# A change to a kernel

A Trainium2 kernel in raw Bass. Each change is traced through the code before it is run; then its result is given, and at the end why.

## The inputs

From the reference program:

~~~python
kernel_name = 'mk_recurrent_d2_jaxref_r8_d0f701'
~~~

The reference program's inputs, by name, type and shape:

~~~text
L0_attn_q: float32 [2, 1024, 256]
L0_attn_Wq: float32 [256, 2048]
L0_attn_bq: float32 [2048]
L0_attn_Wk: float32 [256, 128]
L0_attn_bk: float32 [128]
L0_attn_Wv: float32 [256, 128]
L0_attn_bv: float32 [128]
L0_attn_Wo: float32 [2048, 256]
L0_attn_bo: float32 [256]
L0_ffn_router_weight: float32 [64, 256]
L0_ffn_e_bias: float32 [64]
L0_ffn_w_gate: float32 [64, 256, 88]
L0_ffn_w_up: float32 [64, 256, 88]
L0_ffn_w_down: float32 [64, 88, 256]
L0_ffn_sh_gate: float32 [256, 88]
L0_ffn_sh_up: float32 [256, 88]
L0_ffn_sh_down: float32 [88, 256]
L1_attn_weight_qkv: float32 [384, 256]
L1_attn_weight_proj: float32 [256, 256]
L1_ffn_w_fc: float32 [1024, 256]
L1_ffn_w_proj: float32 [256, 1024]
~~~

## The kernel

This version passes the check below. Parts that the changes do not touch are left out, as marked.

~~~python
from contextlib import ExitStack
import concourse.bass as bass
from concourse import mybir
F32 = mybir.dt.float32
F16 = mybir.dt.float16
I32 = mybir.dt.int32
ACT = mybir.ActivationFunctionType
ALU = mybir.AluOpType
AX = mybir.AxisListType
P = 128
BATCH, SEQ, D = 2, 1024, 256
NTOK = BATCH * SEQ
# ... lines 13 to 15 left out
NE, FF, TOPK, GROUPS, TOPG = 64, 88, 8, 8, 4
# ... lines 17 to 24 left out
QB = 128.0
# ... lines 26 to 29 left out
BIG, SENTINEL = 3.0e38, -3.0e38
# ... lines 31 to 42 left out
NP = NT // 2
GT = 2
PREP = 11
ORDER = [p + NP * i for p in range(NP) for i in range(2)]
# ... lines 47 to 51 left out
LATE_STEPS = [(i, step) for i in range(NT - LATE, NT) for step in range(STEPS)]
NEWTON, ROW_STEPS = 11, 8
RSQRT_SEED = 1597463007.0
WSCALE = 256.0
def build(nc, q, Wk, bk, Wv, bv, Wo, bo, rw, eb, wg, wu, wd, sg, su, sd, wqkv, wpo, wfc, wpj, out):
# ... lines 57 to 63 left out
    with ExitStack() as ctx:
        def sb(name, shape, dt=F32):
            return ctx.enter_context(nc.sbuf_tensor(name, shape, dt))
        def sem(name):
            return ctx.enter_context(nc.semaphore(name))
        two = [ctx.enter_context(nc.psum_tensor(f"two{i}", [P, 1024], F32)) for i in range(4)]
        def bk_(i):
            return two[i // 2][:, (i % 2) * 512:(i % 2) * 512 + 512]
# ... lines 72 to 164 left out
        hi16 = [l1(512).bitcast(F16) for _ in range(GT)]
# ... lines 166 to 174 left out
        att = l1(GT * D).rearrange("p (s n) -> p s n", s=2)
        tg = [l1(GT * D).rearrange("p (s d) -> p s d", s=2) for _ in range(2)]
        tz = l1(GT * D).rearrange("p (q d) -> p q d", q=GT)
        zu = l1(GT * D).rearrange("p (q d) -> p q d", q=GT)
        W = sb("W", [P, 8192])
        hot_b = W[:, :].bitcast(F16).rearrange("p (b t e) -> p b t e", b=SB, t=NT)
        wgu = [W[:, 704 * r:704 * r + 704].rearrange("p (e m k f) -> p e m k f", e=WG, m=2, k=KH) for r in range(WR)]
        wdn = [W[0:FF, 2112 + 512 * r:2624 + 512 * r].rearrange("p (e n) -> p e n", e=WG) for r in range(WR)]
        xg = [W[:, 3648 + 320 * r:3968 + 320 * r] for r in range(XR)]
        xgT = [W[:, 5888 + 256 * r:6144 + 256 * r].rearrange("p (k n) -> p k n", k=KH) for r in range(2)]
        hT = [W[0:FF, 6400 + 128 * r:6528 + 128 * r] for r in range(2)]
        eth = [W[0:FF, 6656 + 128 * r:6784 + 128 * r] for r in range(2)]
        ea = [W[0:FF, 6912 + 128 * r:7040 + 128 * r] for r in range(2)]
        ysb = [W[:, 7168 + 256 * r:7424 + 256 * r] for r in range(YS)]
        hid = [W[:, 2048 * i:2048 * i + 2048].rearrange("p (q f) -> p q f", q=GT) for i in range(2)]
        sq = [W[:, 4096 + FF1 * i:4096 + FF1 * i + FF1] for i in range(GT)]
        attT = W[:, 6144:6144 + GT * D].rearrange("p (s k n) -> p s k n", s=2, k=KH)
        st1 = sb("st1", [P, GT, 6])
        mv1 = sb("mv1", [P, GT, 2])
        amax, qscale, hsum, nmean, ssq, hscale, hbias, tmpc = [
            sb(n, [P, GT]) for n in ("amax", "qscale", "hsum", "nmean", "ssq", "hscale", "hbias", "tmpc")]
        kvscale, fcscale, zhalf = [[sb(f"{n}{i}", [P, GT]) for i in range(2)] for n in ("kvscale", "fcscale", "zhalf")]
        gwc = sb("gwc", [P, 2])
        nv, ny, nt2 = [sb(n, [P, 4 * GT]) for n in ("nv", "ny", "nt2")]
        ni = sb("ni", [P, 4 * GT], I32)
        dif, td = [sb(n, [P, NH1]) for n in ("dif", "td")]
        ld_x = [sem(f"ld_x{c}") for c in range(4)]
        ld_w0 = sem("ld_w0")
        ld_w1 = sem("ld_w1")
        ld_wo = sem("ld_wo")
        ld_w2 = sem("ld_w2")
        ld_sh = sem("ld_sh")
        ld_e = [sem(f"ld_e{r}") for r in range(WR)]
        consts = sem("consts")
        pool_seq = sem("pool_seq")
        wos_done = sem("wos_done")
        dve = sem("dve_seq")
        act = sem("act_seq")
        ln1_var, ln1_std, xn_ready, xn_stored, w_ready, w_stored = [sem(n) for n in (
            "ln1_var", "ln1_std", "xn_ready", "xn_stored", "w_ready", "w_stored")]
        rwT_ps, rwT_ready, xT_ps, xT_ready, logits_ps, tanh_ready, bks_ready = [sem(n) for n in (
            "rwT_ps", "rwT_ready", "xT_ps", "xT_ready", "logits_ps", "tanh_ready", "bks_ready")]
        kv_ps, kv_ready, vt_ps, v_ready, gsum_ready, gw_ps, gw_ready, tern_ready, prep_ps, prep_ready, prep_lo = [sem(n) for n in (
            "kv_ps", "kv_ready", "vt_ps", "v_ready", "gsum_ready", "gw_ps", "gw_ready", "tern_ready", "prep_ps", "prep_ready", "prep_lo")]
        sel_ready, pos_ps, hot_a_ready, tid_ready, hot_ready, slot_ps, slotR_ready, slot_out, slot_in, idx_ps, idxE_ready = [
            sem(n) for n in ("sel_ready", "pos_ps", "hot_a_ready", "tid_ready", "hot_ready", "slot_ps", "slotR_ready", "slot_out", "slot_in",
                             "idx_ps", "idxE_ready")]
        sgu_ps, stanh_ready, shT_ready, sdn_ps, sy_ready, acc_init = [sem(n) for n in (
            "sgu_ps", "stanh_ready", "shT_ready", "sdn_ps", "sy_ready", "acc_init")]
        xg_ld = [sem(f"xg_ld{r}") for r in range(XR)]
        xgT_ps, xgT_ready, gu_ps, gtanh_ready, hT_ready, y_ps, y_ready = [sem(n) for n in (
            "xgT_ps", "xgT_ready", "gu_ps", "gtanh_ready", "hT_ready", "y_ps", "y_ready")]
        y_added = [sem(f"y_added{i}") for i in range(2)]
        acc_ld = [sem(f"acc_ld{i}") for i in range(NP)]
        sc_ps, nmax_ready, probs_ready, pT_ps, pT_act, pT_dve, o_ps, oT_ready, wo_ps, s0_ready = [sem(n) for n in (
            "sc_ps", "nmax_ready", "probs_ready", "pT_ps", "pT_act", "pT_dve", "o_ps", "oT_ready", "wo_ps", "s0_ready")]
        acc_ready, gate_ready, silu_ready, x1_ready, xq_ready, qT_ps, qT_hi_ready, qT_lo_ready = [sem(n) for n in (
            "acc_ready", "gate_ready", "silu_ready", "x1_ready", "xq_ready", "qT_ps", "qT_hi_ready", "qT_lo_ready")]
        scale_ready, qkv_ps, qkv_ready, prod_ready, dif_ready, td_ready, att0_ready, att_ready, attT_ps, attT_ready, s1_ps, s1_ready = [
# ... lines 234 to 241 stand in the diff
        def pair(a, p):
            return a.rearrange("p (s i) d -> p s i d", s=2)[:, :, p, :]
        def heads(a):
            return a.unsqueeze(2).to_broadcast([P, NKV1, REP1, HD1])
        att_h = [att[:, s_, :].rearrange("p (g r d) -> p g r d", r=REP1, d=HD1) for s_ in range(2)]
        block = ctx.enter_context(nc.Block())
        @block.sync
        def _(sp):
            for c in range(4):
                sp.dma_start(x[:, 4 * c:4 * c + 4, :], x_v[:, 4 * c:4 * c + 4, :]).then_inc(ld_x[c], 16)
            sp.dma_start(rw_s, rw).then_inc(ld_w0, 16)
            sp.dma_start(eb_b[:, :], eb.rearrange("(a n) -> a n", a=1).to_broadcast([P, NE])).then_inc(ld_w0, 16)
            for dst, src in ((Wk_s, Wk), (Wv_s, Wv)):
                sp.dma_start(dst[:, :, :], src.rearrange("(p k) n -> p k n", k=KH)).then_inc(ld_w0, 16)
            for dst, src in ((bkc, bk), (bvc, bv)):
                sp.dma_start(dst[:, :], src.rearrange("(p a) -> p a", a=1)).then_inc(ld_w0, 16)
            sp.dma_start(Wo_s, Wo.rearrange("(h p) n -> p h n", p=P)).then_inc(ld_wo, 16)
            for m, src in enumerate((sg, su)):
                sp.dma_start(sgu[:, m, :, :], src.rearrange("(p k) f -> p k f", k=KH)).then_inc(ld_sh, 16)
            sp.dma_start(sdn[:, :], sd).then_inc(ld_sh, 16)
            sp.dma_start(bo_b[:, :], bo.rearrange("(a n) -> a n", a=1).to_broadcast([P, D])).then_inc(ld_sh, 16)
            for c in range(4):
                sp.wait_ge(xn_ready, 4 * c + 4)
                sp.dma_start(tok_v[:, 4 * c:4 * c + 4, 0:D], xn[:, 4 * c:4 * c + 4, :]).then_inc(xn_stored, 16)
            sp.wait_ge(xn_ready, NT)
            sp.dma_start(tok_d[NTOK:NTOK + P, 0:D], xn[:, 0, :]).then_inc(xn_stored, 16)
            sp.wait_ge(w_ready, 1)
            sp.dma_start(tok_v[:, 0:NT, D:D + NE], s_w).then_inc(w_stored, 16)
            sp.dma_start(tok_d[NTOK:NTOK + P, D:D + NE], s_w[:, 0, :]).then_inc(w_stored, 16)
            def load_experts(g):
                r, e = g % WR, g * WG
                for m, src in enumerate((wg, wu)):
                    sp.dma_start(wgu[r][:, :, m, :, :].rearrange("p e k f -> p e (k f)"),
                                 src[e:e + WG].rearrange("e (p k) f -> p e (k f)", k=KH)).then_inc(ld_e[r], 16)
                sp.dma_start(wdn[r], wd[e:e + WG].rearrange("e f n -> f e n")).then_inc(ld_e[r], 16)
            sp.wait_ge(slot_ps, 1)
            for g in range(WR):
                load_experts(g)
            sp.wait_ge(slotR_ready, 1)
            sp.dma_start(slot_d.rearrange("(g p b) -> p g b", p=P, b=SB),
                         slotR[:, :].rearrange("p (g b) -> p g b", b=SB)).then_inc(slot_out, 16)
            sp.wait_ge(slot_out, 16)
            sp.dma_start(slotE[:, :], slot_d.rearrange("(e s) -> e s", s=CAP)).then_inc(slot_in, 16)
            for g in range(WR, NE // WG):
                sp.wait_ge(y_ps, WG * (g - WR + 1))
                load_experts(g)
                if g == 2 * WR:
                    sp.wait_ge(w_stored, 32)
                    sp.dma_start(wfc_s, wfc.rearrange("(c p) d -> p c d", p=P)).then_inc(ld_w1, 16)
                    sp.dma_start(wpj_s, wpj.rearrange("(c p) d -> p c d", p=P)).then_inc(ld_w1, 16)
                    sp.dma_start(wqkv_s, wqkv.rearrange("(c p) d -> p c d", p=P)).then_inc(ld_w2, 16)
                    sp.dma_start(wpo_s, wpo.rearrange("(c p) d -> p c d", p=P)).then_inc(ld_w2, 16)
            for i in range(2):
                sp.wait_ge(y_added[i], 16 * (NE // 2))
            for p in range(NP):
                for a, dst in zip(acc_v, (xn, acc1)):
                    sp.dma_start(pair(dst, p), a[:, 0:NT, :].rearrange("p (s i) d -> p s i d", s=2)[:, :, p, :])\
                        .then_inc(acc_ld[p], 16)
            for p in range(NP):
                for q_ in range(GT):
                    t = p + NP * q_
                    sp.wait_ge(out_ready, GT * p + q_ + 1)
# ... lines 304 to 306 left out
        def _(pool):
            step = [0]
            def then(ins):
                step[0] += 1
                ins.then_inc(pool_seq, 1)
                pool.wait_ge(pool_seq, step[0])
# ... lines 313 to 333 left out
            then(pool.memset(nv[:, :], 1.0))
            pool.memset(gsum[:, :], 0.0).then_inc(consts, 1)
            pool.wait_ge(ld_wo, 16)
            then(pool.tensor_tensor(WoS[:, :], Wo_s[:, 0, :], Wo_s[:, 1, :], ALU.add))
            for h in range(2, HQ):
                ins = pool.tensor_tensor(WoS[:, :], WoS[:, :], Wo_s[:, h, :], ALU.add)
# ... lines 340 to 358 left out
            for n in range(NE):
# ... lines 360 to 364 left out
                pool.indirect_dma_start(out=acc_d[n % 2][:, :],
                                        out_offset=bass.IndirectOffsetOnAxis(ap=idxE[:, n:n + 1], axis=0),
                                        in_=ysb[n % YS], in_offset=None, compute_op=ALU.add)\
                    .then_inc(y_added[n % 2], 16)
            def total(p):
                pool.wait_ge(acc_ld[p], 32)
                pool.tensor_tensor(pair(xn, p), pair(xn, p), pair(acc1, p), ALU.add).then_inc(acc_ready, 1)
            def add_gated(p):
# ... lines 373 to 375 left out
                pool.tensor_tensor(pair(x, p), pair(x, p), tg[p % 2], ALU.add).then_inc(x1_ready, 1)
            def score_products(p):
# ... lines 378 to 386 left out
                then(pool.tensor_tensor(mid, hv, old[:, :, HD1:2 * HD1], ALU.add))
            def attend(p):
# ... lines 389 to 393 left out
                pool.tensor_tensor(att_h[1], att_h[1], heads(mid), ALU.add).then_inc(att_ready, 1)
            def low(n):
                pool.wait_ge(hi_ready, n + 1)
                pool.tensor_tensor(lo16[n % GT], hid[n // GT % 2][:, n % GT, :], hi16[n % GT], ALU.subtract)\
                    .then_inc(lo_ready, 1)
            def finish(n):
                q_, t = n % GT, n // GT + NP * (n % GT)
                pool.wait_ge(zu_ready, n + 1)
                pool.wait_ge(s1_ready, n // GT + 1)
                then(pool.tensor_tensor(zu[:, q_, :], zu[:, q_, :], s1[n // GT % 2][:, q_, :], ALU.mult))
                pool.tensor_tensor(x[:, t, :], x[:, t, :], zu[:, q_, :], ALU.add).then_inc(out_ready, 1)
# ... lines 405 to 425 left out
        def _(sc):
            step = [0]
            def then(ins):
                step[0] += 1
                ins.then_inc(act, 1)
                sc.wait_ge(act, step[0])
# ... lines 432 to 436 left out
            sc.activation(rwT[:, :, :], bk_(4)[:, 0:KH * NE].rearrange("p (k e) -> p k e", k=KH), ACT.Copy).then_inc(rwT_ready, 1)
            root(1)
            for t in range(NT):
                sc.wait_ge(xT_ps, t + 1)
                sc.activation(xT[:, t, :, :], bk_(t % 2)[:, 0:D].rearrange("p (k n) -> p k n", k=KH), ACT.Copy)\
# ... lines 442 to 448 left out
            def take_v(c):
                sc.wait_ge(vt_ps, c + 1)
                sc.activation(v[:, 4 * c:4 * c + 4, :], bk_(c % 2).rearrange("p (t d) -> p t d", t=4), ACT.Copy)\
# ... lines 452 to 469 left out
            def shared_out(c):
                for j in range(2):
                    sc.wait_ge(sdn_ps, 2 * c + j + 1)
                    t = SC * c + 2 * j
                    sc.activation(xn[:, t:t + 2, :], bk_(2 + j).rearrange("p (t d) -> p t d", t=2), ACT.Copy, scale=0.25)\
# ... lines 475 to 492 left out
            def attention_step(t, step):
                if step == 0:
# ... lines 495 to 497 left out
                    sc.activation(probT[t % 2][:, 0:4, :], bk_(0).rearrange("p (i j) -> p i j", i=4), ACT.Copy)\
                        .then_inc(pT_act, 1)
                elif step == 2 and t + 1 < NT:
                    exps(t + 1)
                elif step == 3:
                    sc.wait_ge(o_ps, t + 1)
                    if t >= 2:
                        sc.wait_ge(wo_ps, t - 1)
                    sc.activation(oT[t % 2], bk_(1)[:, 0:P], ACT.Copy).then_inc(oT_ready, 1)
            sc.wait_ge(hot_a_ready, 1)
            for t in range(POOL_T0):
                sc.activation(hot_a[:, t], hot_a[:, t], ACT.Copy, scale=tid[:, t:t + 1]).then_inc(tid_ready, 1)
            shared_gate(2)
            shared_out(1)
            shared_out(2)
            shared_gate(3)
            exps(0)
            shared_out(3)
            for t in range(EARLY):
                for step_ in range(STEPS):
                    attention_step(t, step_)
            def prepare(j):
                sc.wait_ge(prep_ps, j + 1)
                b = bk_(2 + j % 2)
                if j < 4:
                    ins = sc.activation(wfcT[:, j // 2, 512 * (j % 2):512 * (j % 2) + 512], b, ACT.Copy)
                elif j < 8:
                    ins = sc.activation(wpjT[:, 2 * (j - 4):2 * (j - 4) + 2, :],
                                        b.rearrange("p (k n) -> p k n", k=2), ACT.Copy)
                elif j == 8:
                    ins = sc.activation(wpoT[:, :, :], b.rearrange("p (k n) -> p k n", k=KH), ACT.Copy)
                else:
                    ins = sc.activation(wqT_hi[:, j - 9, :], b[:, 0:QKV1], ACT.Copy, scale=WSCALE)
                ins.then_inc(prep_ready, 1)
            def turn(n):
                sc.wait_ge(xgT_ps, n + 1)
                if n >= 2:
                    sc.wait_ge(gu_ps, n - 1)
                sc.activation(xgT[n % 2], bk_(2)[:, 0:D].rearrange("p (k n) -> p k n", k=KH), ACT.Copy)\
                    .then_inc(xgT_ready, 1)
            turn(0)
            for n in range(NE):
                if n + 1 < NE:
                    turn(n + 1)
                sc.wait_ge(gu_ps, n + 1)
                if n >= 2:
                    sc.wait_ge(hT_ready, n - 1)
                sc.activation(eth[n % 2], bk_(6 + n % 2)[0:FF, 0:CAP], ACT.Tanh, scale=0.5).then_inc(gtanh_ready, 1)
                if beside(n):
                    attention_step(*beside(n))
                if n == SUM_AT - 2:
                    sc.wait_ge(ld_w1, 32)
                    for m, w in enumerate((wfc_s, wpj_s)):
                        sc.activation(tern_tmp, w.rearrange("p c d -> p (c d)"), ACT.Abs,
                                      accum_out=gsum[:, m:m + 1]).then_inc(gsum_ready, 1)
                        sc.wait_ge(gsum_ready, m + 1)
                if n == SUM_AT:
                    sc.wait_ge(gw_ps, 1)
                    sc.activation(gwv[:, :], bk_(3)[:, 0:2], ACT.Copy, scale=1.0 / (FF1 * D)).then_inc(gw_ready, 1)
            def gate(p):
                sc.wait_ge(acc_ready, p + 1)
                if p >= 2:
                    sc.wait_ge(x1_ready, p - 1)
                sc.activation(tg[p % 2], pair(xn, p), ACT.Tanh, scale=0.5).then_inc(gate_ready, 1)
            def high_q(p):
                sc.wait_ge(qT_ps, p + 1)
                if p:
# ... lines 565 to 571 stand in the diff
                sc.activation(qkv1[p % 2], bk_(1)[:, 0:QKV1].rearrange("p (g c) -> p g c", g=NKV1), ACT.Copy,
                              scale=kvscale[p % 2][:, 1:2]).then_inc(qkv_ready, 1)
                sc.activation(kv0[p % 2], bk_(1)[:, QKV1:512].rearrange("p (g c) -> p g c", g=NKV1), ACT.Copy,
# ... lines 575 to 581 stand in the diff
                sc.activation(hid[n // GT % 2][:, q_, :], two[1][:, :], ACT.Gelu, scale=fcscale[n // GT % 2][:, q_:q_ + 1],
                              accum_out=hsum[:, q_:q_ + 1]).then_inc(gelu_ready, 1)
            def square(n):
                q_ = n % GT
# ... lines 586 to 591 stand in the diff
                    sc.wait_ge(z_ps, n - 1)
                sc.activation(hiT[n % 2], bk_(4).bitcast(F16), ACT.Copy).then_inc(hT1_ready, 1)
                sc.activation(loT[n % 2], bk_(5).bitcast(F16), ACT.Copy).then_inc(hT1_ready, 1)
            def own_value(p):
                if p:
                    sc.wait_ge(attT_ps, p)
                sc.activation(att_h[0], heads(kv0[p % 2][:, :, HD1:2 * HD1]), ACT.Copy).then_inc(att0_ready, 1)
            def half_tanh(p):
                sc.wait_ge(dif_ready, p + 1)
                sc.activation(td[:, :], dif[:, :], ACT.Tanh, scale=0.5 / HD1 ** 0.5).then_inc(td_ready, 1)
            def take_attT(p):
                sc.wait_ge(attT_ps, p + 1)
                sc.activation(attT, bk_(6).rearrange("p (s k n) -> p s k n", s=2, k=KH), ACT.Copy).then_inc(attT_ready, 1)
            def take_s1(p):
                sc.wait_ge(s1_ps, p + 1)
                if p >= 2:
                    sc.wait_ge(out_ready, GT * (p - 1))
                sc.wait_ge(zhalf_ready, p + 1)
                for q_ in range(GT):
                    ins = sc.activation(s1[p % 2][:, q_, :], bk_(6)[:, D * q_:D * q_ + D], ACT.Copy,
                                        scale=zhalf[p % 2][:, q_:q_ + 1])
                ins.then_inc(s1_ready, 1)
            def gate2(p):
                sc.wait_ge(z_ps, GT * p + GT)
                for q_ in range(GT):
                    sc.activation(tz[:, q_, :], bk_(7)[:, D * q_:D * q_ + D], ACT.Tanh, scale=zhalf[p % 2][:, q_:q_ + 1])\
                        .then_inc(ztanh_ready, 1)
            for k, (t, step_) in enumerate(LATE_STEPS):
                if k < PREP:
                    prepare(k)
                attention_step(t, step_)
                if k in GATE_AT:
                    gate(GATE_AT.index(k))
            high_q(0)
            take_qkv(0)
            for q_ in range(GT):
                gelu(q_)
            high_q(1)
            for p in range(NP + 2):
                if p < NP:
                    for q_ in range(GT):
                        square(GT * p + q_)
                    own_value(p)
                    half_tanh(p)
                if 1 <= p <= NP:
                    take_s1(p - 1)
                if p >= 2:
                    gate2(p - 2)
                if p + 1 < NP:
                    take_qkv(p + 1)
                    for q_ in range(GT):
                        gelu(GT * (p + 1) + q_)
                if p + 2 < NP:
                    high_q(p + 2)
                if p + 3 < NP:
                    gate(p + 3)
                if 1 <= p <= NP:
                    take_hT(GT * (p - 1))
                if p < NP:
# ... lines 651 to 656 stand in the diff
            def mark(ins):
                step[0] += 1
                ins.then_inc(dve, 1)
                return step[0]
            def then(ins):
                ve.wait_ge(dve, mark(ins))
            def centre(c):
                cols = slice(4 * c, 4 * c + 4)
                ve.wait_ge(ln1_std, c + 1)
                then(ve.reciprocal(rstd[:, cols], rstd[:, cols]))
                for t in range(4 * c, 4 * c + 4):
                    ve.tensor_scalar(xn[:, t, :], x[:, t, :], mv[:, t, 0:1], rstd[:, t:t + 1], ALU.subtract, ALU.mult)\
                        .then_inc(xn_ready, 1)
            for c in range(4):
                ve.wait_ge(ld_x[c], 16)
                for t in range(4 * c, 4 * c + 4):
                    last = mark(ve.bn_stats(st[:, t, :], x[:, t, :]))
                ve.wait_ge(dve, last)
                for t in range(4 * c, 4 * c + 4):
                    last = mark(ve.bn_aggr(mv[:, t, :], st[:, t, :]))
                ve.wait_ge(dve, last)
                ve.tensor_scalar(rstd[:, 4 * c:4 * c + 4], mv[:, 4 * c:4 * c + 4, 1], EPS_LN, None, ALU.add).then_inc(ln1_var, 1)
                if c:
                    centre(c - 1)
            centre(3)
            ve.wait_ge(ld_w0, 6 * 16)
            ve.tensor_scalar(bks[:, :], bkc[:, :], 1.0 / DH, None, ALU.mult).then_inc(bks_ready, 1)
            def shared_product(c):
                ve.wait_ge(stanh_ready, c + 1)
                then(ve.scalar_tensor_tensor(out=sh_a, in0=sh_t, scalar=1.0, in1=bk_(0)[0:FF, :], op0=ALU.add, op1=ALU.mult))
                if c >= 2:
                    ve.wait_ge(sdn_ps, 2 * (c - 1))
                ve.tensor_tensor(sh_h[c % 2], sh_a, bk_(1)[0:FF, :], ALU.mult).then_inc(shT_ready, 1)
            def flat(a):
                return a.rearrange("p t e -> p (t e)")
            ve.wait_ge(tanh_ready, 2)
            then(ve.tensor_scalar(flat(s_sig), flat(s_sig), 0.5, 0.5, ALU.mult, ALU.add))
            then(ve.tensor_tensor(s_sc, s_sig, eb_b[:, :].unsqueeze(1).to_broadcast([P, NT, NE]), ALU.add))
            sc_g = flat(s_sc).rearrange("p (g j) -> p g j", j=PER_G)
            mark(ve.tensor_tensor(t_hi1, sc_g[:, :, 0:4], sc_g[:, :, 4:8], ALU.max))
            then(ve.tensor_tensor(t_lo1, sc_g[:, :, 0:4], sc_g[:, :, 4:8], ALU.min))
            mark(ve.tensor_tensor(t_hi2, t_hi1[:, :, 0:2], t_hi1[:, :, 2:4], ALU.max))
            mark(ve.tensor_tensor(t_m2, t_hi1[:, :, 0:2], t_hi1[:, :, 2:4], ALU.min))
            then(ve.tensor_tensor(t_l2, t_lo1[:, :, 0:2], t_lo1[:, :, 2:4], ALU.max))
            then(ve.tensor_tensor(t_lo2, t_m2, t_l2, ALU.max))
            mark(ve.tensor_tensor(t_hi3, t_hi2[:, :, 0:1], t_hi2[:, :, 1:2], ALU.max))
            mark(ve.tensor_tensor(t_m3, t_hi2[:, :, 0:1], t_hi2[:, :, 1:2], ALU.min))
            then(ve.tensor_tensor(t_l3, t_lo2[:, :, 0:1], t_lo2[:, :, 1:2], ALU.max))
            then(ve.tensor_tensor(t_lo3, t_m3, t_l3, ALU.max))
            ve.wait_ge(consts, 1)
            then(ve.tensor_tensor(gsp[:, :, 0:GROUPS], t_hi3.rearrange("p (t g) j -> p t (g j)", t=NT),
                                  t_lo3.rearrange("p (t g) j -> p t (g j)", t=NT), ALU.add))
            for t in range(NT):
                last = mark(ve.max(mx8[:, t, :], gsp[:, t, 0:GROUPS]))
            ve.wait_ge(dve, last)
            then(ve.tensor_copy(rep8[:, :, 0:TOPG], mx8[:, :, 0:TOPG]))
            for t in range(NT):
                last = mark(ve.match_replace(gr[:, t, :], rep8[:, t, :], gsp[:, t, :], BIG))
            ve.wait_ge(dve, last)
# ... lines 716 to 719 left out
            then(ve.tensor_scalar(flat(s_masked), flat(s_masked), 0.0, None, ALU.add))
            for t in range(NT):
                last = mark(ve.max(mx8[:, t, :], s_masked[:, t, :]))
            ve.wait_ge(dve, last)
            for t in range(NT):
                last = mark(ve.match_replace(s_rep[:, t, :], mx8[:, t, :], s_masked[:, t, :], BIG))
            ve.wait_ge(dve, last)
            then(ve.tensor_scalar(sel16, s_rep.rearrange("p t e -> p e t"), BIG / 2, None, ALU.is_ge))
            ve.tensor_tensor_scan(cum16.rearrange("p e t -> p (e t)"), keep16.rearrange("p e t -> p (e t)"),
                                  sel16.rearrange("p e t -> p (e t)"), 0.0, ALU.mult, ALU.add).then_inc(sel_ready, 1)
# ... lines 730 to 734 left out
            mark(ve.tensor_copy(pos_i, pos))
            then(ve.scalar_tensor_tensor(out=s_sel, in0=pos, scalar=float(CAP), in1=s_sel, op0=ALU.is_lt,
                                         op1=ALU.mult))
            mark(ve.tensor_scalar(flat(a_i), flat(pos_i), 4, None, ALU.logical_shift_right))
            then(ve.tensor_scalar(flat(b_i), flat(pos_i), SB - 1, None, ALU.bitwise_and))
            mark(ve.scalar_tensor_tensor(out=a16, in0=s_sel, scalar=-128.0, in1=a_i, op0=ALU.mult, op1=ALU.add))
# ... lines 741 to 744 left out
            def take_projected(t):
                ve.wait_ge(wo_ps, t + 1)
                ve.scalar_tensor_tensor(out=s0[:, ORDER[t], :], in0=bk_(1)[:, 0:D], scalar=rinv[:, t:t + 1], in1=bo_b[:, :],
                                        op0=ALU.mult, op1=ALU.add).then_inc(s0_ready, 1)
            def attention_step(t, step):
                if step == 0 and t:
                    take_projected(t - 1)
                elif step == 1 and t + 1 < NT:
                    top(t + 1)
                elif step == 2:
# ... lines 755 to 758 left out
                elif step == 3:
# ... lines 760 to 771 left out
            then(ve.tensor_reduce(den[:, :], s_w, AX.X, ALU.add))
            then(ve.tensor_scalar(den[:, :], den[:, :], 1e-20, None, ALU.add))
# ... lines 774 to 782 left out
            ve.tensor_reduce(slotR[:, :], slot_m, AX.X, ALU.add).then_inc(slotR_ready, 1)
# ... lines 784 to 789 left out
            then(ve.tensor_tensor(empty[:, :], empty[:, :], bk_(6)[:, 0:NE], ALU.add))
            ve.tensor_scalar(idxE[:, :], empty[:, :], -1.0, None, ALU.add).then_inc(idxE_ready, 1)
# ... lines 792 to 799 left out
            def thresholds():
                ve.wait_ge(gw_ready, 1)
                mark(ve.tensor_scalar(gwc[:, 0:1], gwv[:, 0:1], 1.0 / QB, None, ALU.mult))
                mark(ve.tensor_scalar(gwc[:, 1:2], gwv[:, 1:2], 0.5 / QB, None, ALU.mult))
                then(ve.tensor_scalar(thr[:, :], gwv[:, :], EPS_Q, 0.5, ALU.add, ALU.mult))
# ... lines 805 to 811 left out
            for n in range(NE):
                gu = bk_(6 + n % 2)
                ve.wait_ge(gtanh_ready, n + 1)
                then(ve.scalar_tensor_tensor(out=ea[n % 2], in0=eth[n % 2], scalar=1.0, in1=gu[0:FF, 0:CAP],
                                             op0=ALU.add, op1=ALU.mult))
# ... lines 817 to 828 left out
            def low_weights(j):
                ve.wait_ge(prep_ready, 10 + j)
                ve.scalar_tensor_tensor(out=wqT_lo[:, j, :], in0=bk_(2 + (9 + j) % 2)[:, 0:QKV1], scalar=WSCALE,
                                        in1=wqT_hi[:, j, :], op0=ALU.mult, op1=ALU.subtract).then_inc(prep_lo, 1)
            newton_at = [0]
            def newton(k, cols):
                v, y, t_, i_ = nv[:, cols], ny[:, cols], nt2[:, cols], ni[:, cols]
                if k:
                    ve.wait_ge(dve, newton_at[0])
                if k == 0:
                    ins = ve.tensor_scalar(i_, v.bitcast(I32), 1, None, ALU.logical_shift_right)
                elif k == 1:
                    ins = ve.tensor_scalar(y.bitcast(I32), i_, -1.0, RSQRT_SEED, ALU.mult, ALU.add)
                elif k % 3 == 2:
                    ins = ve.tensor_tensor(t_, y, y, ALU.mult)
                elif k % 3 == 0:
                    ins = ve.scalar_tensor_tensor(out=t_, in0=t_, scalar=-0.5, in1=v, op0=ALU.mult, op1=ALU.mult)
                else:
                    ins = ve.scalar_tensor_tensor(out=y, in0=t_, scalar=1.5, in1=y, op0=ALU.add, op1=ALU.mult)
                newton_at[0] = mark(ins)
            def silu(p):
                ve.wait_ge(gate_ready, p + 1)
                ve.scalar_tensor_tensor(out=tg[p % 2], in0=tg[p % 2], scalar=1.0, in1=pair(xn, p), op0=ALU.add, op1=ALU.mult)\
                    .then_inc(silu_ready, 1)
            def moments(p):
                ve.wait_ge(x1_ready, p + 1)
                for q_ in range(GT):
                    last = mark(ve.bn_stats(st1[:, q_, :], x[:, p + NP * q_, :]))
                ve.wait_ge(dve, last)
                for q_ in range(GT):
                    last = mark(ve.bn_aggr(mv1[:, q_, :], st1[:, q_, :]))
                ve.wait_ge(dve, last)
                var = mv1[:, :, 1]
                mark(ve.tensor_scalar(nv[:, 0:GT], var, EPS_LN, None, ALU.add))
                then(ve.tensor_scalar(nv[:, GT:2 * GT], var, 1.0 + EPS_Q, EPS_Q * EPS_LN, ALU.mult, ALU.add))
            row_at = [0]
            def quantise(k, p):
                xp = xq[p % 2]
                if k == 0:
                    if p >= 2:
                        ve.wait_ge(qT_ps, p - 1)
                elif k not in (1, 6):
                    ve.wait_ge(dve, row_at[0])
                if k < 2:
                    ins = ve.tensor_scalar(xp[:, k, :], x[:, p + NP * k, :], mv1[:, k, 0:1], None, ALU.subtract)
                elif k == 2:
                    ins = ve.tensor_reduce(amax[:, :], xp, AX.X, ALU.max, apply_absolute_value=True)
                elif k == 3:
                    ins = ve.reciprocal(qscale[:, :], amax[:, :])
                elif k == 4:
                    ins = ve.tensor_scalar(qscale[:, :], qscale[:, :], QB, None, ALU.mult)
                elif k < 7:
                    q_ = k - 5
                    ins = ve.tensor_scalar(xp[:, q_, :], xp[:, q_, :], qscale[:, q_:q_ + 1], QB, ALU.mult, ALU.min)
                else:
                    ve.tensor_scalar(xp, xp, -QB, None, ALU.max).then_inc(xq_ready, 1)
                    return
                row_at[0] = mark(ins)
            def scales_and_rows(p, cols):
                for k in range(NEWTON):
# ... lines 889 to 902 stand in the diff
                ve.wait_ge(qT_hi_ready, p + 1)
                ve.tensor_tensor(qT_lo, bk_(0).rearrange("p (q k n) -> p q k n", q=GT, k=KH), qT_hi, ALU.subtract)\
                    .then_inc(qT_lo_ready, 1)
            def score_difference(p):
                ve.wait_ge(prod_ready, p + 1)
                ve.tensor_reduce(dif[:, :].rearrange("p (g r) -> p g r", r=REP1), pr, AX.X, ALU.add).then_inc(dif_ready, 1)
            def means(p):
                ve.wait_ge(gelu_ready, GT * p + GT)
                ve.tensor_scalar(nmean[:, :], hsum[:, :], -1.0 / FF1, None, ALU.mult).then_inc(nmean_ready, 1)
            def spreads(p):
                for q_ in range(GT):
                    ve.wait_ge(sq_ready, GT * p + q_ + 1)
# ... lines 915 to 923 stand in the diff
                ve.scalar_tensor_tensor(out=zhalf[p % 2][:, :], in0=tmpc[:, :], scalar=gwc[:, 1:2], in1=ny[:, 2 * GT:3 * GT],
# ... lines 925 to 947 stand in the diff
                    silu(GATE_AT.index(k))
                if k == PREP:
                    for j in range(2):
                        low_weights(j)
                if k == MOMENTS_AT:
                    moments(0)
                    scales_and_rows(0, slice(0, 2 * GT))
                    product_scales(0)
            take_projected(NT - 1)
            low_q(0)
            moments(1)
            scales_and_rows(1, slice(0, 2 * GT))
            product_scales(1)
            low_q(1)
            for p in range(NP + 2):
                if p < NP:
                    means(p)
                if p + 2 < NP:
                    moments(p + 2)
# ... lines 967 to 975 stand in the diff
                    product_scales(p + 2)
                    low_q(p + 2)
                if p + 3 < NP:
# ... lines 979 to 984 stand in the diff
            pe.wait_ge(ld_w0, 6 * 16)
            for k in range(KH):
                ins = pe.transpose(bk_(4)[:, NE * k:NE * k + NE], rw_s.rearrange("e (n k) -> e k n", k=KH)[:, k, :],
                                   ident[0:NE, 0:NE])
            ins.then_inc(rwT_ps, 1)
            def logits(t):
                pe.wait_ge(xT_ready, t + 1)
                for k in range(KH):
                    ins = pe.matmul(bk_(2 + t // 8)[:, NE * (t % 8):NE * (t % 8) + NE], xT[:, t, k, :], rwT[:, k, :],
                                    start=(k == 0), stop=(k == KH - 1))
                if t % 8 == 7:
                    ins.then_inc(logits_ps, 1)
            for t in range(NT):
                pe.wait_ge(xn_ready, t + 1)
                if t >= 2:
                    pe.wait_ge(xT_ready, t - 1)
                for k in range(KH):
                    ins = pe.transpose(bk_(t % 2)[:, P * k:P * k + P],
                                       xn[:, t, :].rearrange("p (n k) -> p k n", k=KH)[:, k, :], ident[:, :])
                ins.then_inc(xT_ps, 1)
                if t == 0:
                    pe.wait_ge(rwT_ready, 1)
                if t >= 1:
                    logits(t - 1)
            logits(NT - 1)
            def turn_v(c):
                pe.wait_ge(kv_ready, 2 * c + 2)
                if c >= 2:
                    pe.wait_ge(v_ready, c - 1)
                for t in range(4):
                    at = P * (4 * c + t)
                    ins = pe.transpose(bk_(c % 2)[:, P * t:P * t + P], vT[:, at:at + P], ident[:, :])
                ins.then_inc(vt_ps, 1)
            pe.wait_ge(xT_ready, NT)
            for c in range(4):
                if c >= 2:
                    pe.wait_ge(kv_ready, 2 * (c - 1))
                for b, w in ((4, Wk_s), (5, Wv_s)):
                    for k in range(KH):
                        ins = pe.matmul(bk_(b + 2 * (c % 2)), w[:, k, :], xT[:, 4 * c:4 * c + 4, k, :], start=(k == 0),
                                        stop=(k == KH - 1))
                    ins.then_inc(kv_ps, 1)
                if c:
                    turn_v(c - 1)
            turn_v(3)
            pe.wait_ge(ld_sh, 4 * 16)
            def shared_up(c):
                if c:
                    pe.wait_ge(shT_ready, c)
                for m in range(2):
                    for k in range(KH):
                        ins = pe.matmul(bk_(m)[0:FF, :], sgu[:, m, k, :], xT[:, SC * c:SC * c + SC, k, :], start=(k == 0),
                                        stop=(k == KH - 1))
                ins.then_inc(sgu_ps, 1)
            def shared_down(c):
                pe.wait_ge(shT_ready, c + 1)
                for j in range(2):
                    if c:
                        pe.wait_ge(sy_ready, 2 * (c - 1) + j + 1)
# ... lines 1044 to 1065 left out
            def score(t):
                if t:
                    pe.wait_ge(probs_ready, t)
                for h in range(2):
                    at = (ORDER[t] // NP) * SEQ + 512 * h
                    rows = slice(P * ORDER[t], P * ORDER[t] + P)
                    ins = pe.matmul(two[2][:, 512 * h:512 * h + 512], vT[:, rows], kT[:, at:at + 512],
                                    start=True, stop=True)
                ins.then_inc(sc_ps, 1)
            def turn_probs(t, h):
# ... lines 1076 to 1078 left out
                elif t:
# ... lines 1080 to 1087 left out
            def attention_step(t, step):
                if step == 0:
# ... lines 1090 to 1092 left out
                elif step == 1 and t + 1 < NT:
                    score(t + 1)
                elif step == 2:
                    turn_probs(t, 1)
                elif step == 3:
# ... lines 1098 to 1168 left out
            def prepare(j):
# ... lines 1170 to 1174 left out
                elif j < 8:
                    parts = [wpj_s[:, c, P * k:P * k + P] for k in (2 * (j - 4), 2 * (j - 4) + 1) for c in range(2)]
                elif j == 8:
# ... lines 1178 to 1180 left out
                for i, part in enumerate(parts):
# ... lines 1182 to 1186 left out
            for k, (t, step_) in enumerate(LATE_STEPS):
# ... lines 1188 to 1212 left out
            def fc(n):
                if n:
                    pe.wait_ge(gelu_ready, n)
                for h in range(2):
                    for i, (k, part) in enumerate((k, part) for k in range(KH) for part in (qT_hi, qT_lo)):
                        ins = pe.matmul(bk_(2 + h), part[:, n % GT, k, :], wfcT[:, k, 512 * h:512 * h + 512],
                                        start=(i == 0), stop=(i == 3))
                ins.then_inc(fc_ps, 1)
# ... lines 1221 to 1237 left out
            def turn_hidden(n):
                pe.wait_ge(lo_ready, n + 1)
                if n:
                    pe.wait_ge(hT1_ready, 2 * n)
                for b, part in ((4, hi16), (5, lo16)):
# ... lines 1243 to 1245 left out
                ins.then_inc(hT1_ps, 1)
            def down1(n):
                pe.wait_ge(hT1_ready, 2 * n + 2)
                if n >= GT:
                    pe.wait_ge(zu_ready, n // GT * GT)
# ... lines 1251 to 1300 left out
~~~

## The check

Each version is built for the chip and then run in the instruction-level simulator with its race detector on. The run must end, and the outputs must be finite and agree with the reference within bounds. A version can fail by a data race, a semaphore race, a deadlock, NaN or inf, wrong values, a read of memory that it has not written, or a refusal by the build. The simulator fills memory that was never written with NaN and refuses most reads of bytes that still belong to an earlier tile. The race detector takes semaphore waits and drains, with what follows from them, as order. Queue order serves between TensorE's matmuls and transposes, except in the row-tile case below; on another engine it does not order a compute instruction's write after an earlier compute instruction's read, whatever the distance. It also counts as data races, when nothing orders them, two engines on one PSUM bank and 32-partition quadrant, reads included; two matmuls from different row tiles of one tiling mode into one bank and quadrant; and two Pool instructions in which different Q7 cores both read or both write the same 16 partitions, the cores being counted from each operand's start partition. A wait on an engine's compute instruction covers its earlier compute instructions. Most reads of SBUF or PSUM bytes last written under another tensor's name are refused, padding included.

## Change 1, to the kernel above

~~~diff
--- before.py
+++ after.py
@@ -234,8 +234,8 @@
             sem(n) for n in ("scale_ready", "qkv_ps", "qkv_ready", "prod_ready", "dif_ready", "td_ready", "att0_ready",
                              "att_ready", "attT_ps",
                              "attT_ready", "s1_ps", "s1_ready")]
-        fc_ps, gelu_ready, nmean_ready, sq_ready, zhalf_ready, hi_ready, lo_ready, hT1_ps, hT1_ready = [
-            sem(n) for n in ("fc_ps", "gelu_ready", "nmean_ready", "sq_ready", "zhalf_ready",
+        fc_ps, gelu_ready, nmean_ready, sq_ready, zhalf_ready, clip_ready, hi_ready, lo_ready, hT1_ps, hT1_ready = [
+            sem(n) for n in ("fc_ps", "gelu_ready", "nmean_ready", "sq_ready", "zhalf_ready", "clip_ready",
                              "hi_ready", "lo_ready", "hT1_ps", "hT1_ready")]
         z_ps, ztanh_ready, zu_ready, out_ready, out_stored = [sem(n) for n in (
             "z_ps", "ztanh_ready", "zu_ready", "out_ready", "out_stored")]
@@ -565,7 +565,7 @@
                     sc.wait_ge(fc_ps, GT * p)
                 sc.activation(qT_hi, bk_(0).rearrange("p (q k n) -> p q k n", q=GT, k=KH), ACT.Copy).then_inc(qT_hi_ready, 1)
             def take_qkv(p):
-                sc.wait_ge(scale_ready, p + 1)
+                sc.wait_ge(scale_ready, 2 * p + 2)
                 sc.wait_ge(qkv_ps, p + 1)
                 if p >= 2:
                     sc.wait_ge(att_ready, p - 1)
@@ -575,7 +575,7 @@
                               scale=kvscale[p % 2][:, 0:1]).then_inc(qkv_ready, 1)
             def gelu(n):
                 q_ = n % GT
-                sc.wait_ge(scale_ready, n // GT + 1)
+                sc.wait_ge(scale_ready, 2 * (n // GT) + 2)
                 sc.wait_ge(fc_ps, n + 1)
                 if n >= 2 * GT:
                     sc.wait_ge(lo_ready, n - 2 * GT + 1)
@@ -586,6 +586,11 @@
                 sc.wait_ge(nmean_ready, n // GT + 1)
                 sc.activation(sq[q_], hid[n // GT % 2][:, q_, :], ACT.Square, bias=nmean[:, q_:q_ + 1], scale=1.0,
                               accum_out=ssq[:, q_:q_ + 1]).then_inc(sq_ready, 1)
+            def high(n):
+                sc.wait_ge(clip_ready, n + 1)
+                if n >= GT:
+                    sc.wait_ge(hT1_ps, n - GT + 1)
+                sc.activation(hi16[n % GT], hid[n // GT % 2][:, n % GT, :], ACT.Copy).then_inc(hi_ready, 1)
             def take_hT(n):
                 sc.wait_ge(hT1_ps, n + 1)
                 if n >= 2:
@@ -651,6 +656,9 @@
                     take_attT(p)
                 if 1 <= p <= NP:
                     take_hT(GT * (p - 1) + 1)
+                if p < NP:
+                    for q_ in range(GT):
+                        high(GT * p + q_)
         @block.vector
         def _(ve):
             step = [0]
@@ -889,14 +897,15 @@
                     newton(k, cols)
                     if k < ROW_STEPS and p < NP:
                         quantise(k, p)
+                    elif ROW_STEPS <= k < ROW_STEPS + GT and 4 <= p:
+                        silu2(GT * (p - 4) + k - ROW_STEPS)
                 ve.wait_ge(dve, newton_at[0])
             def product_scales(p):
                 if p >= 2:
                     ve.wait_ge(qkv_ready, 2 * (p - 1))
                     ve.wait_ge(gelu_ready, GT * (p - 1))
-                mark(ve.scalar_tensor_tensor(out=kvscale[p % 2][:, :], in0=amax[:, :], scalar=1.0 / (QB * WSCALE),
-                                             in1=ny[:, 0:GT], op0=ALU.mult, op1=ALU.mult))
-                ve.wait_ge(dve, step[0])
+                ve.scalar_tensor_tensor(out=kvscale[p % 2][:, :], in0=amax[:, :], scalar=1.0 / (QB * WSCALE),
+                                        in1=ny[:, 0:GT], op0=ALU.mult, op1=ALU.mult).then_inc(scale_ready, 1)
                 ve.scalar_tensor_tensor(out=fcscale[p % 2][:, :], in0=amax[:, :], scalar=gwc[:, 0:1], in1=ny[:, GT:2 * GT],
                                         op0=ALU.mult, op1=ALU.mult).then_inc(scale_ready, 1)
             def low_q(p):
@@ -915,9 +924,11 @@
                     mark(ve.tensor_reduce(nv[:, 3 * GT + q_:3 * GT + q_ + 1], sq[q_], AX.X, ALU.max))
                 then(ve.tensor_scalar(nv[:, 2 * GT:3 * GT], ssq[:, :], 1.0 / FF1, EPS_Q, ALU.mult, ALU.add))
             def hidden_scales(p):
-                then(ve.tensor_scalar(hscale[:, :], ny[:, 3 * GT:], QB, None, ALU.mult))
-                then(ve.tensor_tensor(hbias[:, :], hscale[:, :], nmean[:, :], ALU.mult))
-                then(ve.tensor_tensor(tmpc[:, :], nv[:, 3 * GT:], ny[:, 3 * GT:], ALU.mult))
+                mark(ve.tensor_scalar(hscale[:, :], ny[:, 3 * GT:], QB, None, ALU.mult))
+                got = mark(ve.tensor_tensor(tmpc[:, :], nv[:, 3 * GT:], ny[:, 3 * GT:], ALU.mult))
+                ve.wait_ge(dve, got - 1)
+                mark(ve.tensor_tensor(hbias[:, :], hscale[:, :], nmean[:, :], ALU.mult))
+                ve.wait_ge(dve, got)
                 if p >= 2:
                     ve.wait_ge(ztanh_ready, GT * (p - 1))
                     ve.wait_ge(s1_ready, p - 1)
@@ -925,23 +936,19 @@
                                         op0=ALU.mult, op1=ALU.mult).then_inc(zhalf_ready, 1)
             def quantise_hidden(p):
                 rows = [hid[p % 2][:, q_, :] for q_ in range(GT)]
+                ve.wait_ge(dve, step[0])
                 for q_, h in enumerate(rows):
                     last = mark(ve.tensor_scalar(h, h, hscale[:, q_:q_ + 1], hbias[:, q_:q_ + 1], ALU.mult, ALU.add))
                 ve.wait_ge(dve, last)
                 for h in rows:
-                    last = mark(ve.tensor_scalar(h, h, QB, -QB, ALU.min, ALU.max))
+                    ve.tensor_scalar(h, h, QB, -QB, ALU.min, ALU.max).then_inc(clip_ready, 1)
+            def silu2(n):
+                p, q_ = n // GT, n % GT
+                ve.wait_ge(ztanh_ready, GT * p + GT)
                 if p:
-                    ve.wait_ge(hT1_ps, GT * p)
-                for q_, h in enumerate(rows):
-                    ve.wait_ge(dve, last - GT + 1 + q_)
-                    ve.tensor_copy(hi16[q_], h).then_inc(hi_ready, 1)
-            def silu2(p):
-                ve.wait_ge(ztanh_ready, GT * p + GT)
-                for q_ in range(GT):
-                    if p:
-                        ve.wait_ge(out_ready, GT * (p - 1) + q_ + 1)
-                    ve.scalar_tensor_tensor(out=zu[:, q_, :], in0=tz[:, q_, :], scalar=1.0, in1=bk_(7)[:, D * q_:D * q_ + D],
-                                            op0=ALU.add, op1=ALU.mult).then_inc(zu_ready, 1)
+                    ve.wait_ge(out_ready, GT * (p - 1) + q_ + 1)
+                ve.scalar_tensor_tensor(out=zu[:, q_, :], in0=tz[:, q_, :], scalar=1.0, in1=bk_(7)[:, D * q_:D * q_ + D],
+                                        op0=ALU.add, op1=ALU.mult).then_inc(zu_ready, 1)
             for k, (t, step_) in enumerate(LATE_STEPS):
                 attention_step(t, step_)
                 if k in GATE_AT:
@@ -967,9 +974,6 @@
                 if p < NP:
                     score_difference(p)
                     spreads(p)
-                if p >= 2:
-                    silu2(p - 2)
-                if p < NP:
                     scales_and_rows(p + 2, slice(0, 4 * GT))
                     hidden_scales(p)
                 if p + 2 < NP:
@@ -979,6 +983,9 @@
                     silu(p + 3)
                 if p < NP:
                     quantise_hidden(p)
+                else:
+                    for q_ in range(GT):
+                        silu2(GT * (p - 2) + q_)
         @block.tensor
         def _(pe):
             pe.wait_ge(consts, 1)
~~~

### Trace

1. The hunks in order.
- Semaphore list: `clip_ready` is added to both the name list and the `sem(n)` tuple.
- `take_qkv`, `gelu`: the waits on `scale_ready` become `2 * p + 2` and `2 * (n // GT) + 2`.
- New Scalar function `high(n)`: waits `clip_ready` and `hT1_ps`, reads `hid`, writes `hi16`, raises `hi_ready`. It is called for two rows at the end of each trip p < NP.
- `scales_and_rows`: at k = 8 and 9 with argument p >= 4, one `silu2` row is issued.
- `product_scales`: `kvscale` raises `scale_ready` in place of a mark and a wait.
- `hidden_scales`: `hscale`, `tmpc`, `hbias` are reordered with two waits.
- `quantise_hidden`: a wait is added at the start, the clips raise `clip_ready`, and the copies to `hi16` leave the Vector queue.
- `silu2` takes a row; its loop call moves into `scales_and_rows`, with an `else` for p >= NP.

2. Names and counts. The list and the tuple both grow by one at the same position, after `zhalf_ready`, giving ten and ten. The visible semaphores come to about 127, with WR = 3 and XR = 7 from the W offsets. The Trainium skill's overview gives 256 per core. Closed.

3. `scale_ready`. `product_scales(p)` now raises it twice, so after p = 0 it is 2, after p = 1 it is 4, after p = 7 it is 16. `take_qkv(0)` waits 2, `gelu(2)` waits 4, `gelu(15)` waits 16. All increments come from the Vector queue and no wait is for an odd value. Both products are therefore complete for each reader.

4. Does dropping the wait after `kvscale` leave a write after a read? `kvscale` and `fcscale` read `amax` and `ny`; both were settled by `ve.wait_ge(dve, newton_at[0])`. They write different tensors. The next writers of `amax` and `ny` are in the following `scales_and_rows`. In loop trip p, `quantise_hidden(p)` follows with `ve.wait_ge(dve, last)`, and a wait on a later instruction covers the two. In the prologue, `moments(1)` has waits on marked `bn_stats` and `bn_aggr` before `scales_and_rows(1)`. After `product_scales(1)` comes `moments(2)` with the same waits. Overwriting the old `kvscale` slot is guarded by `qkv_ready` and the old `fcscale` slot by `gelu_ready`.

5. `hidden_scales`. `hscale` is mark got-1, `tmpc` is got. `ve.wait_ge(dve, got - 1)` precedes `hbias`, which reads `hscale`; `ve.wait_ge(dve, got)` precedes `zhalf`, which reads `tmpc`. Is `hbias` complete before `quantise_hidden` uses it? The new `ve.wait_ge(dve, step[0])` is at or past its mark. Older reads of `hscale` and `hbias` in the previous trip were covered by the `wait_ge(dve, last)` there, and the previous `zhalf` read of `tmpc` by the same wait. `nmean` is overwritten by `means(p+1)`, after that wait as well.

6. `silu2` coverage. Loop trip p calls `scales_and_rows(p + 2)`, so the condition holds from p = 2: k = 8 gives n = 2(p-2), k = 9 gives 2(p-2)+1. Trip 2 does rows 0, 1; trip 5 does 6, 7; trip 7 does 10, 11. Trips 8 and 9 take the `else`: 12, 13 and 14, 15. All 16 rows appear once, in order. `quantise` stops at k = 7 and NEWTON is 11, so k = 8 and 9 exist. The prologue calls use p = 0 and 1 and skip it.

7. `silu2` hazards. It reads `tz` and bank 7 after `ztanh_ready` >= 2p+2, hence after both tanh reads of bank 7, so Scalar and Vector do not meet in the bank. The next TensorE writes of bank 7 wait in `down1` for `zu_ready` of the whole earlier pair. `zu[q_]` is rewritten after `out_ready` for that row. The next write of `tz` needs `z_ps`, which follows `zu_ready`. Closed.

8. Clip to `high`. Clips raise `clip_ready` to n+1 per row; `high(n)` waits n+1, so row n is finished. For n = 0 and 1 there is no `hT1_ps` wait. For n = 2 the wait is 1, so `turn_hidden(0)` has read `hi16[0]`; it had itself waited `lo_ready` 1, so Pool's read in `low(0)` is over too. For n = 15 the wait is 14, meaning `turn_hidden(13)`. `lo16[n % GT]` has no own wait in `low`, but `hi_ready` now carries the same `hT1_ps` order through Scalar.

9. Rewrite of `hid`. `gelu(n)` from n = 4 waits `lo_ready` n-3; that `low` waited `hi_ready`, so the Vector clip, the Scalar copy and Pool's subtract on that row all precede it. The first write of `hi16` inherits, through `clip_ready`, the order the Vector queue had at that place, so an earlier tenant of those `l1` bytes is no worse guarded.

10. Operands of `high`. `hid` row is 1024 fp32 in SBUF, `hi16` is 512 words as F16, thus 1024 elements. A Scalar copy to 16 bits in SBUF is legal. Any rounding difference is absorbed, since `low` subtracts the actual `hi16`.

11. Can moving the copy to Scalar close a cycle? Scalar trip p ends with `high(p)` rows, which need Vector trip p to its end. Vector trip p waits on `gelu` p, `sq_ready` p, `ztanh_ready` of p-2, `qT_hi_ready` p+3 from `high_q(p+2)`, and `gate_ready` p+4 from `gate(p+3)`. All of these are issued earlier on Scalar in trip p or before.
Scalar's `take_qkv(p+1)` needs `product_scales(p+1)`, done in Vector trip p-1. `take_hT` in trip p needs rows of p-1, whose `high` ended trip p-1.

12. Does TensorE or Pool need order that is now reversed? `high(p)` follows `take_attT(p)`. On TensorE, `turn_hidden(2p)` waits `hT1_ready` 4p, raised by `take_hT(2p-1)`, which stands after `take_attT(p)` in Scalar trip p. So the earlier code already forced the attention transpose of p ahead of `turn_hidden(2p)` for p >= 1. On Pool, `low(2p)` must come after `attend(p)`; otherwise `attend(p)` would wait behind `low`, which waits for `high`, which waits for `take_attT(p)`. Pool's loop is left out. The `add_gated`, `total` and `score_products` calls whose results Vector trip p waits on, directly or through Scalar, before the clips are already forced before `low`. The `attend` order alone is not settled by printed lines.

13. Moving `silu2` later: `quantise` at k = 0 waits `qT_ps` p-1 for its argument, that is pair p of the loop, long finished, and k = 1 to 7 wait only on `dve`. `hidden_scales` waits `ztanh_ready` 2(p-1) and `s1_ready` p-1, both from Scalar work before `high(p)`. No cycle appears.

14. Weighing. No fault was found in the printed lines. The riskiest access is the Scalar write of `hi16`, closed by `sc.wait_ge(hT1_ps, n - GT + 1)` together with `lo_ready` before `turn_hidden`. What remains is Pool's unseen order of `attend` and `low`, where a reversal would give a deadlock. The forecast is that the version passes.

Verdict before the run: it passes the check (chance of passing: 83 in 100).

### Result

The version passed the check.

## Why change 1 passed

A near version failed with a data race:

~~~text
RaceCondition: Single-core race (core 0)
READ(hbias) without proper synchronization with prior op WRITE(hbias) which is DVE instruction #569, but this READ is only synchronized with DVE instructions through #568.
Prior Instruction I-3424 : DVE TensorTensor wait:S[dve_seq]>=318 out=[dt.float32@hbias_set:[[2, 128], [1, 2]]] in=[dt.float32@hscale_set:[[2, 128], [1, 2]], dt.float32@nmean_set:[[2, 128], [1, 2]]] op=AluOpType.mult  update:S[dve_seq]++1
[cut]
~~~

From that version to this one:

~~~diff
--- before.py
+++ after.py
@@ -937,4 +937,5 @@
             def quantise_hidden(p):
                 rows = [hid[p % 2][:, q_, :] for q_ in range(GT)]
+                ve.wait_ge(dve, step[0])
                 for q_, h in enumerate(rows):
                     last = mark(ve.tensor_scalar(h, h, hscale[:, q_:q_ + 1], hbias[:, q_:q_ + 1], ALU.mult, ALU.add))
~~~

The easiest break is `hbias`. In the original kernel `then(ve.tensor_tensor(hbias...))` waited for it at once. The change only marks it, and the later `ve.wait_ge(dve, got)` stops at `tmpc`, one count earlier. `product_scales`, `low_q` and `silu`, as printed, add no `dve` wait that covers it, so the first reader, the affine `tensor_scalar` in `quantise_hidden`, needs its own. The new `ve.wait_ge(dve, step[0])` supplies it: nothing marks between, so `step[0]` is `hbias`'s count, `got + 1`.

The near version lacks only that line. Its message names the write of `hbias`, DVE #569, itself issued behind `dve_seq>=318` (the `got - 1` wait), and a read synchronized only through #568. #568 is likely `tmpc`, and the reader likely the affine step; the printed part names neither.

The deciding rule is the check's: semaphore waits and drains give order. The Trainium skill's Vector page agrees that the engine's own drain does not make a same-engine read-after-write safe. It also measured that one intervening Vector op removed the stale read, and `zhalf` stands between here; the near version on a chip is not run.

The copies moved to Scalar stay ordered by `clip_ready`, `hT1_ps` and `hi_ready`.

The trace in hindsight. The forecast was right. Step 5 decided it: it asked whether `hbias` is complete before `quantise_hidden` and closed that with `ve.wait_ge(dve, step[0])`, the line the near version lacks. Recounted: 16 on `scale_ready` after eight pairs, 16 `silu2` rows, 127 semaphores. Step 14 ranked `hi16` as riskiest, while the near run broke at `hbias`. Step 12 left Pool's order of `attend` and `low` open because those lines are left out; the pass settles that no deadlock arises. Step 9 on earlier tenants of the `l1` bytes also leaned on left-out lines; no race was reported there.

To carry over. When Vector instructions are reordered so that a wait stops at an earlier mark, take each result marked after it and find the wait that covers its count before its first reader, even when that reader is in another function on the same engine.
